# A change to a kernel

A Trainium2 kernel in raw Bass. Each change is traced through the code before it is run; then its result is given, and at the end why.

## The inputs

The reference program's inputs, by name, type and shape:

~~~text
L0_attn_a_x: float32 [4, 512, 128]
L0_attn_a_W1: float32 [128, 256]
L0_attn_a_b1: float32 [256]
L0_attn_a_W2: float32 [128, 256]
L0_attn_a_b2: float32 [256]
L0_attn_a_conv_w: float32 [256, 4]
L0_attn_a_conv_b: float32 [256]
L0_attn_a_A_log: float32 [256, 16]
L0_attn_a_x_proj_w: float32 [256, 96]
L0_attn_a_dt_proj_w: float32 [64, 256]
L0_attn_a_dt_proj_b: float32 [256]
L0_attn_a_D_skip: float32 [256]
L0_attn_a_Wo: float32 [256, 128]
L0_attn_a_bo: float32 [128]
L0_attn_b_Wqkv: float32 [384, 128]
L0_attn_b_bqkv: float32 [384]
L0_attn_b_Wd: float32 [128, 128]
L0_attn_b_bd: float32 [128]
L0_ffn_ln1_g: float32 [128]
L0_ffn_ln1_b: float32 [128]
L0_ffn_ln2_g: float32 [128]
L0_ffn_ln2_b: float32 [128]
L0_ffn_wq: float32 [128, 128]
L0_ffn_bq: float32 [128]
L0_ffn_wk: float32 [128, 128]
L0_ffn_bk: float32 [128]
L0_ffn_wv: float32 [128, 128]
L0_ffn_bv: float32 [128]
L0_ffn_wo: float32 [128, 128]
L0_ffn_bo: float32 [128]
L0_ffn_gate_w: float32 [128, 8]
L0_ffn_gate_b: float32 [8]
L0_ffn_w1: float32 [8, 128, 512]
L0_ffn_b1: float32 [8, 512]
L0_ffn_w2: float32 [8, 512, 128]
L0_ffn_b2: float32 [8, 128]
~~~

## The kernel

This version passes the check below. Parts that the changes do not touch are left out, as marked.

~~~python
from contextlib import ExitStack, contextmanager
import numpy as np
import concourse.bass as bass
import concourse.mybir as mybir
F32 = mybir.dt.float32
U32 = mybir.dt.uint32
BF16 = mybir.dt.bfloat16
ALU = mybir.AluOpType
ACT = mybir.ActivationFunctionType
AX = mybir.AxisListType
P = 128
B, S, H = 4, 512, 128
T = B * S
TPB = S // P
# ... lines 15 to 18 left out
NH, HD = 16, 8
E, F = 8, 512
# ... lines 21 to 124 left out
def mamba_phase(core, nc):
    sem, x_sb = core.sem, core.x
    with ExitStack() as ctx:
# ... lines 128 to 167 left out
        with nc.Block() as block:
# ... lines 169 to 261 left out
            def _(dve):
# ... lines 263 to 333 left out
                def add_output(b):
                    tiles = bass.ds(b * TPB, TPB)
                    dve.wait_ge(s["o_ps"], b + 1)
                    dve.wait_ge(s["bias_out"], B)
                    dve.sem_inc(s["passed"], 1)
                    nc.vector.tensor_tensor(x_sb[:, tiles, :], x_sb[:, tiles, :],
                                            ps[:, Y, :].rearrange("p (t h) -> p t h", t=TPB),
                                            ALU.add).then_inc(s["x_out"], 1)
# ... lines 342 to 373 left out
            def _(pe):
# ... lines 375 to 417 left out
                def first_rows(b):
                    for m in range(2):
                        pe.wait_ge(s["b_sb"], b * N_STATE + m + FREE["b_sb"])
                        spread(b, B_BANK, m).then_inc(s["b_ps"], 1)
                    pe.wait_ge(s["hC_out"], b * N_STATE + FREE["hC_out"])
                    spread(b, C_BANK, N_STATE).then_inc(s["c_ps"], 1)
# ... lines 424 to 472 left out
PARTS = 3
QK_ROWS = PARTS * PARTS * HD
SHIFT_ROWS = QK_ROWS + PARTS
HEAD_COLS = 32
GROUP = P // HEAD_COLS
GROUPS = NH // GROUP
# ... lines 479 to 496 left out
UNITS = NH * TPB
# ... lines 498 to 503 left out
def ffn_phase(core, nc, tag):
    x_sb, w = core.x, core.w
    rows_scr, y_scr = core.rows_scr[tag], core.y_scr
    q_scr, k_scr, m_scr = core.q_scr, core.k_scr, core.m_scr
    with ExitStack() as ctx:
# ... lines 509 to 542 left out
        first = sb("first", [P, TPB])
# ... lines 544 to 579 left out
        op_in = [[core.sem(f"{tag}op_in_{o}_{g}") for g in range(GROUPS)] for o in range(2)]
        xs_in = [core.sem(f"{tag}xs_in_{j}") for j in range(SLOTS)]
        def q_op(b, rows):
# ... lines 583 to 598 left out
        with nc.Block() as block:
# ... lines 600 to 794 left out
            def _(dve):
# ... lines 796 to 837 left out
                        nc.vector.tensor_copy(out[:, 0, :], minus).then_inc(s["m_split"], 1)
                    elif step == 1:
                        dve.wait_ge(s["m_split"], done + 1)
                        nc.vector.tensor_tensor(max_rest[:, :], minus, out[:, 0, :], ALU.subtract).then_inc(s["m_split"], 1)
                    elif step == 2:
                        dve.wait_ge(s["m_split"], done + 2)
                        nc.vector.tensor_copy(out[:, 1, :], max_rest[:, :]).then_inc(s["m_split"], 1)
                    elif step == 3:
                        dve.wait_ge(s["m_split"], done + 3)
                        nc.vector.tensor_tensor(max_rest[:, :], max_rest[:, :], out[:, 1, :], ALU.subtract).then_inc(s["m_split"], 1)
                    else:
                        dve.wait_ge(s["m_split"], done + 4)
                        nc.vector.tensor_copy(out[:, 2, :], max_rest[:, :]).then_inc(s["m_split"], 1)
# ... lines 851 to 1032 left out
                def stage(j):
                    own = dve.value_load(owner[0:1, j:j + 1], min_val=0, max_val=E - 1)
# ... lines 1035 to 1058 left out
            def _(pe):
# ... lines 1060 to 1083 left out
                def for_maximum(b, u):
                    hd, t, n = u // TPB, u % TPB, b * UNITS + u
# ... lines 1086 to 1102 left out
                def score(b, u):
# ... lines 1104 to 1111 left out
                    hd = g * GROUP + hh
# ... lines 1113 to 1238 left out
                pe.wait_ge(s["o_raw_out"], B * GROUPS)
# ... lines 1240 to 1246 left out
                        up(j + 1)
                    down(j)
BLK = 16
# ... lines 1250 to 1258 stand in the diff
    e_scr, z_scr, x_scr = core.e_scr, core.z_scr, core.x_scr
    with ExitStack() as ctx:
        def sb(name, shape, dt=F32):
# ... lines 1262 to 1274 left out
        q_op = sb("q_op", [SHIFT_ROWS, NH, S], BF16)
        k_op = sb("k_op", [SHIFT_ROWS, NH, S], BF16)
        v_raw = sb("v_raw", [P, 2, TPB, NH, HD])
        vn = sb("vn", [P, 4, NH, HD])
# ... lines 1279 to 1298 left out
        g_nat = sb("g_nat", [P, PADDED])
        a_nat = sb("a_nat", [P, PADDED])
        a_all = sb("a_all", [P, TPB, PADDED])
        gT = sb("gT", [P, 2, P])
        aT = sb("aT", [P, 2, P])
        names = ("passed set ones_in ln_stats ln_mv ln_var ln_rstd ln_done swapped rot1 rot2 rot3 prod_out split parts_stored "
                 "op_in bias_out m_split diff_out eii_out vn_out m_stored m_in sums_out z_out z_stored z_in e_stored e_in "
                 "zi_out blk_step x_stored x_in g_ps gT_sb gn_ps gn_sb at_ps at_sb an_ps an_sb "
                 "act_ps act_out dve_ps dve_out").split()
        s = {n: core.sem("d_" + n) for n in names}
        TILES_N = B * TPB
        OFF_GROUPS = [0, NH // 4, NH // 2, NH]
        DIAG_GROUPS = NH // 4
        GROUPS_OF = [DIAG_GROUPS + n for n in OFF_GROUPS]
        BLK_STEPS = 2 * BLK
        SPLIT_OPS = 2 * PARTS - 1
        SHIFT_OPS = SPLIT_OPS - 1
        def bt(n):
            return n // TPB, n % TPB
        def later_tiles(n):
            b, t = bt(n)
            return b * (TPB - 1) + t
        def rows_of(t):
            return slice(t * P, (t + 1) * P)
        def of_head(t, hd):
            return t[:, hd * HEAD_COLS:(hd + 1) * HEAD_COLS]
        def heads_of(half):
            return slice(half * NH // 2, (half + 1) * NH // 2)
        def own_cols(t, half):
            n = NH // 2 * HEAD_COLS
            pairs = t[:, half * n:(half + 1) * n + 2 * HD].rearrange("p (g r) -> p g r", g=2)
            return pairs[:, :, 0:n // 2].rearrange("p g (h c) -> p g h c", h=GROUP)[:, :, :, 0:HD]
        def by_group(t):
            return t.rearrange("p (g h) d -> p g h d", g=2)
        def step_bank(half):
            return ps[:, STEP[half], 0:P]
        def turn_bank(half):
            return ps[:, TURN[half], 0:P]
        def turned_cols(half):
            return turn_bank(half).rearrange("p (h c) -> p h c", h=GROUP)[:, :, 0:2 * HD].rearrange(
                "p h (g d) -> p g h d", g=2)
        def in_program(n):
            return 0 <= n < TILES_N
# ... lines 1342 to 1360 stand in the diff
            m = n + 3
            if not in_program(m):
# ... lines 1363 to 1371 stand in the diff
        def act_use(kind, n, i=0):
            act_place[kind, n, i] = len(act_place)
        def dve_use(kind, n, i=0):
            dve_place[kind, n, i] = len(dve_place)
        for n in range(-LEAD, TILES_N):
# ... lines 1377 to 1401 stand in the diff
        dve_use("output", TILES_N - 1)
        def in_act(kind, n, i=0):
            return act_place[kind, n, i] + 1
# ... lines 1405 to 1410 left out
        def all_scores(n):
            return in_act("score", n, GROUPS_OF[n % TPB] - 1)
        def own_block_scores(n):
            return in_act("score", n, DIAG_GROUPS - 1)
        def all_mt(n):
            return in_act("mt", n, len(MT_HOOKS) - 1)
        def previous_later(n):
            return n - 1 if (n - 1) % TPB else n - 2
        with nc.Block() as block:
            @block.gpsimd
            def _(pool):
# ... lines 1422 to 1431 left out
                def output_bias(b):
                    tiles = slice(b * TPB, (b + 1) * TPB)
                    pool.wait_ge(s["ln_done"], b + 1)
                    nc.gpsimd.tensor_tensor(x_sb[:, tiles, :], x_sb[:, tiles, :],
                                            row(core, "d_bd").unsqueeze(1).to_broadcast([P, TPB, H]),
                                            ALU.add).then_inc(s["bias_out"], 1)
# ... lines 1438 to 1442 left out
            def _(sp):
# ... lines 1444 to 1449 left out
                def operands(b):
                    if b >= 1:
                        sp.wait_ge(s["act_ps"], all_scores(b * TPB - 1))
                    sp.dma_start(q_op[0:QK_ROWS, :, :], query_rows(q_scr[b])).then_inc(s["op_in"], 16)
                    for i in range(PARTS):
                        sp.dma_start(k_op[rows_of_part(i), :, :], key_rows(k_scr[b])).then_inc(s["op_in"], 16)
                def shifts(n):
                    t = n % TPB
                    sp.wait_ge(s["m_split"], SHIFT_OPS * (n + 1))
                    sp.dma_start(m_scr[n].rearrange("j h s -> h j s"), max_part[:, :, :]).then_inc(s["m_stored"], 16)
                    sp.wait_ge(s["m_stored"], 16 * (n + 1))
                    sp.dma_start(q_op[QK_ROWS:SHIFT_ROWS, :, rows_of(t)], m_scr[n]).then_inc(s["m_in"], 16)
                def blocks_out(n):
                    sp.wait_ge(s["act_out"], own_block_scores(n))
                    for k in range(BLKS):
                        own = slice(k * BLK, (k + 1) * BLK)
                        sp.dma_start(e_scr[n, k].rearrange("h i j -> i h j"), e_nat[own, n % 3, :, own]).then_inc(s["e_stored"], 16)
                    sp.wait_ge(s["e_stored"], 16 * BLKS * (n + 1))
                    if n >= 1:
                        sp.wait_ge(s["blk_step"], BLK_STEPS * (n - 1) + 1)
                    sp.dma_start(e_blk[:, :, :], e_scr[n].rearrange("k h i j -> (k h) i j")).then_inc(s["e_in"], 16)
                def sums_out(n):
                    sp.wait_ge(s["act_out"], in_act("column", n))
                    sp.dma_start(z_scr[n].rearrange("k h i -> h k i"), zT[:, :].rearrange("h (k i) -> h k i", i=BLK)).then_inc(
                        s["z_stored"], 16)
                    sp.wait_ge(s["z_stored"], 16 * (n + 1))
                    if n >= 1:
                        sp.wait_ge(s["zi_out"], n)
                    sp.dma_start(z_blk[:, :], z_scr[n].rearrange("k h i -> (k h) i")).then_inc(s["z_in"], 16)
                def inverses(n):
# ... lines 1480 to 1482 left out
                    if n >= 2:
                        sp.wait_ge(s["at_ps"], 2 * BLKS * (n - 2) + 2)
                        sp.wait_ge(s["act_ps"], all_mt(n - 2))
                    for k in range(BLKS):
                        own = slice(k * BLK, (k + 1) * BLK)
                        sp.dma_start(xT[own, n % 2, :, own], x_scr[n, k].rearrange("h c i -> c h i")).then_inc(s["x_in"], 16)
# ... lines 1489 to 1505 left out
            def _(act):
                def turned_in(b):
# ... lines 1508 to 1510 left out
                    nc.scalar.copy(hT, act_bank("hT", b)).then_inc(s["act_out"], 1)
                def biased(b, i):
# ... lines 1513 to 1515 left out
                    nc.scalar.activation(qk[:, i, :], act_bank("qk", b, i), ACT.Identity,
                                         bias=vec(core, ("dbq", "dbk")[i])).then_inc(s["act_out"], 1)
                def own_exponential(n):
                    act.wait_ge(s["diff_out"], n + 1)
                    if n >= 4:
                        act.wait_ge(s["z_out"], n - 3)
                    nc.scalar.activation(eii[:, n % 4, :], diff[:, :], ACT.Exp, scale=SCALE).then_inc(s["eii_out"], 1)
                def exponential(n, i):
                    b, t = bt(n)
                    if i == 0 and n >= 3:
                        act.wait_ge(s["act_ps"], all_mt(n - 3))
                    if i == DIAG_GROUPS and b >= 1:
                        act.wait_ge(s["g_ps"], 2 * later_tiles(n - TPB))
                    act.wait_ge(s["act_ps"], in_act("score", n, i))
                    bank = act_bank("score", n, i)
                    if i < DIAG_GROUPS:
                        nc.scalar.activation(e_nat[:, n % 3, i * GROUP:(i + 1) * GROUP, :].rearrange("p h j -> p (h j)"), bank,
                                             ACT.Exp, scale=SCALE).then_inc(s["act_out"], 1)
                    else:
                        heads = NH // OFF_GROUPS[t]
                        g = i - DIAG_GROUPS
                        nc.scalar.activation(e_off[t][:, g * heads:(g + 1) * heads, :, :].rearrange("p h j i -> p (h j i)"),
                                             bank[:, 0:heads * t * P], ACT.Exp, scale=SCALE).then_inc(s["act_out"], 1)
                def multiplied(n, i):
                    act.wait_ge(s["act_ps"], in_act("mt", n, i))
                    nc.scalar.copy(mT[:, n % 2, i * GROUP:(i + 1) * GROUP, :].rearrange("p h i -> p (h i)"),
                                   act_bank("mt", n, i)).then_inc(s["act_out"], 1)
                def sums_leave(n):
                    act.wait_ge(s["act_ps"], in_act("sums", n))
                    if later_tiles(n) >= 2:
                        act.wait_ge(s["dve_ps"], in_dve("turned_sums", previous_later(n)))
                    nc.scalar.copy(z_off[:, :], act_bank("sums", n)[:, 0:P]).then_inc(s["act_out"], 1)
                def sums_turned(n):
                    act.wait_ge(s["act_ps"], in_act("column", n))
                    if n >= 1:
                        act.wait_ge(s["z_stored"], 16 * n)
                    nc.scalar.copy(zT[:, :], act_bank("column", n)[0:NH, 0:P]).then_inc(s["act_out"], 1)
                def beside(n, h):
                    m = maxima_done(n, h - 1)
                    if m is not None:
                        own_exponential(m)
                    for i in scores_in(n, h):
# ... lines 1558 to 1568 stand in the diff
                def turned(n, half, k):
                    act.wait_ge(s["an_ps"], 2 * (n * BLKS + k) + half + 1)
                    out = a_all[:, n % TPB, :] if k == TURNS else a_nat[:, :]
# ... lines 1572 to 1585 stand in the diff
            def _(dve):
                nc.vector.memset(xT_blk[:, :, :], 0.0).then_inc(s["set"], 1)
                nc.vector.memset(g_nat[:, :], 0.0).then_inc(s["set"], 1)
# ... lines 1589 to 1606 left out
                def normed(b):
                    dve.wait_ge(s["ln_rstd"], b + 1)
                    if b >= 1:
                        dve.wait_ge(s["dve_ps"], in_dve("own", b - 1))
# ... lines 1611 to 1620 left out
                def rotated(b, step):
                    if step == 0:
                        dve.wait_ge(s["act_out"], in_act("qk", b, 1))
# ... lines 1624 to 1639 left out
                def own_scores(b):
                    dve.wait_ge(s["dve_ps"], in_dve("own", b))
                    nc.vector.tensor_copy(sii[:, b % 2, :, :], dve_bank("own", b)[:, 0:TPB * NH].rearrange(
                        "p (t h) -> p t h", t=TPB)).then_inc(s["dve_out"], 1)
                def maximum(n, hd):
                    dve.wait_ge(s["dve_ps"], in_dve("maximum", n, hd))
                    nc.vector.tensor_reduce(row_min[:, n % 2, hd:hd + 1], dve_bank("maximum", n, hd)[:, 0:(n % TPB + 1) * P], AX.X,
                                            ALU.max, negate=True).then_inc(s["dve_out"], 1)
                def own_difference(n):
                    b, t = bt(n)
                    dve.wait_ge(s["dve_out"], max(in_dve("maximum", n, NH - 1), in_dve("own", b)))
                    if n >= 1:
                        dve.wait_ge(s["eii_out"], n)
                    nc.vector.tensor_tensor(diff[:, :], sii[:, b % 2, t, :], row_min[:, n % 2, :], ALU.add).then_inc(s["diff_out"], 1)
                def shift_split(n):
                    done = SHIFT_OPS * n
                    dve.wait_ge(s["dve_ps"], in_dve("turned_maxima", n))
                    if n >= 1:
                        dve.wait_ge(s["m_stored"], 16 * n)
                    turned = dve_bank("turned_maxima", n)[0:NH, 0:P]
                    nc.vector.tensor_copy(max_part[:, 0, :], turned).then_inc(s["m_split"], 1)
                    dve.wait_ge(s["m_split"], done + 1)
                    nc.vector.tensor_tensor(max_rest[:, :], turned, max_part[:, 0, :], ALU.subtract).then_inc(s["dve_out"], 1)
                def shift_rest(n):
                    done = SHIFT_OPS * n
                    dve.wait_ge(s["dve_out"], in_dve("turned_maxima", n))
                    nc.vector.tensor_copy(max_part[:, 1, :], max_rest[:, :]).then_inc(s["m_split"], 1)
                    dve.wait_ge(s["m_split"], done + 2)
                    nc.vector.tensor_tensor(max_rest[:, :], max_rest[:, :], max_part[:, 1, :], ALU.subtract).then_inc(s["m_split"], 1)
                    dve.wait_ge(s["m_split"], done + 3)
                    nc.vector.tensor_copy(max_part[:, 2, :], max_rest[:, :]).then_inc(s["m_split"], 1)
                def own_values(n):
                    b, t = bt(n)
                    dve.wait_ge(s["eii_out"], n + 1)
                    dve.wait_ge(s["dve_out"], in_dve("values", b))
                    nc.vector.tensor_tensor(vn[:, n % 4, :, :], v_raw[:, b % 2, t, :, :],
                                            eii[:, n % 4, :].unsqueeze(2).to_broadcast([P, NH, HD]), ALU.mult).then_inc(s["vn_out"], 1)
                def block_sums(n, g):
                    dve.wait_ge(s["act_out"], own_block_scores(n))
                    if n >= 1:
                        dve.wait_ge(s["act_ps"], in_act("column", n - 1))
                    heads = slice(g * GROUP, (g + 1) * GROUP)
                    nc.vector.tensor_reduce(z_col[:, heads], e_nat[:, n % 3, heads, :], AX.X, ALU.add).then_inc(s["sums_out"], 1)
                def own_sum(n):
                    dve.wait_ge(s["sums_out"], GROUPS * (n + 1))
                    dve.wait_ge(s["eii_out"], n + 1)
                    nc.vector.tensor_tensor(z_col[:, :], z_col[:, :], eii[:, n % 4, :], ALU.add).then_inc(s["z_out"], 1)
                def off_sum(n):
                    dve.wait_ge(s["z_out"], n + 1)
                    dve.wait_ge(s["dve_ps"], in_dve("turned_sums", n))
                    turned = dve_bank("turned_sums", n)[:, 0:P].rearrange("p (h c) -> p h c", h=GROUP)[:, :, 0:GROUPS]
                    nc.vector.tensor_tensor(z_col[:, :].rearrange("p (g h) -> p g h", g=GROUPS),
                                            z_col[:, :].rearrange("p (g h) -> p g h", g=GROUPS),
                                            turned.rearrange("p h g -> p g h"), ALU.add).then_inc(s["dve_out"], 1)
                def normalized(n):
                    dve.wait_ge(s["z_in"], 16 * (n + 1))
                    nc.vector.reciprocal(zi_blk[:, :], z_blk[:, :]).then_inc(s["zi_out"], 1)
                    dve.wait_ge(s["zi_out"], n + 1)
                    dve.wait_ge(s["e_in"], 16 * (n + 1))
                    nc.vector.tensor_tensor(m_blk[:, :, :], e_blk[:, :, :], zi_blk[:, :].unsqueeze(2).to_broadcast([P, BLK, BLK]),
                                            ALU.mult).then_inc(s["blk_step"], 1)
                def inverse_row(n, i):
                    done = BLK_STEPS * n
                    dve.wait_ge(s["blk_step"], done + 2 * i - 1)
                    nc.vector.tensor_tensor(prod[:, 0:i, 0:i], xT_blk[:, 0:i, 0:i],
                                            m_blk[:, i, 0:i].unsqueeze(1).to_broadcast([P, i, i]),
                                            ALU.mult).then_inc(s["blk_step"], 1)
                    dve.wait_ge(s["blk_step"], done + 2 * i)
                    nc.vector.tensor_reduce(xT_blk[:, 0:i, i], prod[:, 0:i, 0:i], AX.X, ALU.add).then_inc(s["blk_step"], 1)
                def inverse_scaled(n):
                    dve.wait_ge(s["blk_step"], BLK_STEPS * n + BLK_STEPS - 1)
                    if n >= 1:
                        dve.wait_ge(s["x_stored"], 16 * n)
# ... lines 1713 to 1721 stand in the diff
                        own_difference(m)
                        shift_split(m)
                        shift_rest(m)
                    m = maxima_done(n, h - 1)
                    if m is not None:
                        own_values(m)
# ... lines 1728 to 1756 stand in the diff
                        rotated(b, h)
                def add_output(n):
# ... lines 1759 to 1784 stand in the diff
                    dve.wait_ge(s["at_sb"], 2 * BLKS * n + 2)
                def added(n, half, k):
                    own = slice(k * BLK, (k + 1) * BLK)
                    dve.wait_ge(s["at_ps"], 2 * (n * BLKS + k) + half + 1)
# ... lines 1789 to 1803 stand in the diff
                def act_free(kind, n, i=0):
                    if act_place[kind, n, i] >= 2:
                        pe.wait_ge(s["act_out"], act_place[kind, n, i] - 1)
# ... lines 1807 to 1811 left out
                def turn_in(b):
                    pe.wait_ge(s["ln_done"], b + 1)
                    bank = act_free("hT", b)
                    for t in range(TPB):
                        last = nc.tensor.transpose(bank[:, rows_of(t)], xh[:, t, :], core.ident[:, :])
                    last.then_inc(s["act_ps"], 1)
                def project_values(b):
                    pe.wait_ge(s["act_out"], in_act("hT", b))
                    bank = dve_free("values", b)
                    for t in range(TPB):
                        last = nc.tensor.matmul(bank[:, rows_of(t)], hT[:, rows_of(t)], w["d_wqkv"][:, 2 * H:3 * H],
                                                start=True, stop=True)
                    last.then_inc(s["dve_ps"], 1)
                def project(b, i):
                    pe.wait_ge(s["act_out"], in_act("hT", b))
                    nc.tensor.matmul(act_free("qk", b, i), w["d_wqkv"][:, i * H:(i + 1) * H], hT,
                                     start=True, stop=True).then_inc(s["act_ps"], 1)
                def own_scores(b):
                    pe.wait_ge(s["prod_out"], b + 1)
                    bank = dve_free("own", b)
                    for t in range(TPB):
                        last = nc.tensor.matmul(bank[:, t * NH:(t + 1) * NH], swap[:, 0, rows_of(t)], w["head_sum"],
                                                start=True, stop=True)
                    last.then_inc(s["dve_ps"], 1)
                def for_maximum(n, hd):
                    b, t = bt(n)
                    cols = (t + 1) * P
                    if t == 0 and hd == 0:
                        pe.wait_ge(s["op_in"], 16 * (1 + PARTS) * (b + 1))
                    bank = dve_free("maximum", n, hd)
                    nc.tensor.matmul(bank[:, 0:cols], q_op[0:QK_ROWS, hd, rows_of(t)], k_op[0:QK_ROWS, hd, 0:cols],
                                     start=True, stop=False)
                    nc.tensor.matmul(bank[:, rows_of(t)], w["ident_b"], w["mask_up"],
                                     start=False, stop=True).then_inc(s["dve_ps"], 1)
                def turn_maxima(n):
                    pe.wait_ge(s["dve_out"], in_dve("maximum", n, NH - 1))
                    nc.tensor.transpose(dve_free("turned_maxima", n)[0:NH, 0:P], row_min[:, n % 2, :],
                                        core.ident[:, :]).then_inc(s["dve_ps"], 1)
                def score(n, i):
                    b, t = bt(n)
                    if i == 0:
                        pe.wait_ge(s["m_in"], 16 * (n + 1))
                        if n == 0:
                            pe.wait_ge(s["ones_in"], 16)
                    bank = act_free("score", n, i)
                    own = rows_of(t)
                    if i < DIAG_GROUPS:
                        nc.tensor.matmul(bank, w["ident_b"], w["mask_diag4"], start=True, stop=False)
                        for hh in range(GROUP):
                            hd = i * GROUP + hh
                            last = nc.tensor.matmul(bank[:, hh * P:(hh + 1) * P], q_op[:, hd, own], k_op[:, hd, own],
                                                    start=False, stop=(hh == GROUP - 1))
                    else:
                        heads = NH // OFF_GROUPS[t]
                        g = i - DIAG_GROUPS
                        for hh in range(heads):
                            hd = g * heads + hh
                            for j in range(t):
                                c = (hh * t + j) * P
                                last = nc.tensor.matmul(bank[:, c:c + P], k_op[:, hd, rows_of(j)], q_op[:, hd, own],
                                                        start=True, stop=True)
                    last.then_inc(s["act_ps"], 1)
                def sums(n):
                    t = n % TPB
                    pe.wait_ge(s["act_out"], all_scores(n))
                    bank = act_free("sums", n)
                    for g in range(GROUPS):
                        for j in range(t):
                            for hh in range(GROUP):
                                last = nc.tensor.matmul(bank[hh * HEAD_COLS:(hh + 1) * HEAD_COLS, 0:P], w["ones_at"][:, g, :],
                                                        e_off[t][:, g * GROUP + hh, j, :], start=(g == 0 and j == 0),
                                                        stop=(g == GROUPS - 1 and j == t - 1))
                    last.then_inc(s["act_ps"], 1)
                def turn_sums(n):
                    pe.wait_ge(s["act_out"], in_act("sums", n))
                    nc.tensor.transpose(dve_free("turned_sums", n)[:, 0:P], z_off[:, :], core.ident[:, :]).then_inc(
                        s["dve_ps"], 1)
                def turn_column(n):
                    if n % TPB:
                        pe.wait_ge(s["dve_out"], in_dve("turned_sums", n))
                    else:
                        pe.wait_ge(s["z_out"], n + 1)
                    nc.tensor.transpose(act_free("column", n)[0:NH, 0:P], z_col[:, :], core.ident[:, :]).then_inc(
                        s["act_ps"], 1)
                def multiplied(n, i):
                    if i == 0:
                        pe.wait_ge(s["x_in"], 16 * BLKS * (n + 1))
                    bank = act_free("mt", n, i)
                    for hh in range(GROUP):
                        hd = i * GROUP + hh
                        last = nc.tensor.matmul(bank[:, hh * P:(hh + 1) * P], e_nat[:, n % 3, hd, :], xT[:, n % 2, hd, :],
# ... lines 1903 to 1911 stand in the diff
                        turn_maxima(m)
                    for i in scores_in(n, h):
                        score(n + 3, i)
                    for m, hd in maxima_in(n, h):
# ... lines 1916 to 1929 stand in the diff
                def head(half, gl, hh):
                    return (2 * half + gl) * GROUP + hh
                def side_by_side(half, lhs, rhs, rows, cols, done):
                    for gl in range(2):
                        for hh in range(GROUP):
                            hd = head(half, gl, hh)
                            last = nc.tensor.matmul(ps[hh * HEAD_COLS:(hh + 1) * HEAD_COLS, STEP[half], cols],
                                                    of_head(lhs[rows, :], hd), rhs(hd), start=(gl == 0), stop=(gl == 1))
                    last.then_inc(done, 1)
                def turn_half(half, src, done):
                    nc.tensor.transpose(turn_bank(half), src[:, half, :], core.ident[:, :]).then_inc(done, 1)
# ... lines 1941 to 1946 left out
                def from_earlier(n, half):
                    t = n % TPB
                    pe.wait_ge(s["an_sb"], 2 * BLKS * n - 1 + half)
                    for gl in range(2):
                        for j in range(t):
                            for hh in range(GROUP):
                                hd = head(half, gl, hh)
                                last = nc.tensor.matmul(
                                    ps[hh * HEAD_COLS:(hh + 1) * HEAD_COLS, STEP[half], 0:P],
                                    of_head(a_all[:, j, :], hd), e_off[t][:, hd, j, :],
                                    start=(gl == 0 and j == 0), stop=(gl == 1 and j == t - 1))
                    last.then_inc(s["g_ps"], 1)
                def inverse(n, half):
                    pe.wait_ge(s["gn_sb"], 2 * n + half + 1)
                    side_by_side(half, g_nat[:, :], lambda hd: xT[:, n % 2, hd, :], slice(0, P), slice(0, P), s["at_ps"])
                def product(n, half, k):
                    pe.wait_ge(s["an_sb"], 2 * (n * BLKS + k - 1) + half + 1)
                    own = slice(k * BLK, (k + 1) * BLK)
                    rows = slice(0, k * BLK)
                    side_by_side(half, a_nat[:, :], lambda hd: mT[rows, n % 2, hd, own], rows, own, s["at_ps"])
                def turned(n, half, k):
                    pe.wait_ge(s["at_sb"], 2 * (n * BLKS + k) + half + 1)
                    if n >= 1 and k == 0:
                        pe.wait_ge(s["an_sb"], 2 * BLKS * n - 1 + half)
                    turn_half(half, aT, s["an_ps"])
                pe.wait_ge(s["set"], 5)
                for n in range(-LEAD, TILES_N):
                    if n >= 0:
                        if n % TPB:
                            for half in range(2):
# ... lines 1977 to 2000 stand in the diff
                        turned(n, 1, TURNS)
                output(TILES_N - 1)
def store_phase(core, nc):
# ... lines 2004 to 2020 left out
def build(nc, arrays, layers=(0, 1, 2, 3)):
    core = Core()
    with ExitStack() as ctx:
# ... lines 2024 to 2041 left out
        core.q_scr = nc.dram_tensor("q_scr", [B, PARTS, HD, NH, S], BF16, kind="Internal").ap()
        core.k_scr = nc.dram_tensor("k_scr", [B, HD, PARTS, NH, S], BF16, kind="Internal").ap()
# ... lines 2044 to 2046 left out
        core.m_scr = nc.dram_tensor("m_scr", [B, PARTS, NH * TPB, P], BF16, kind="Internal").ap()
# ... lines 2048 to 2074 left out
~~~

## The check

Each version is built for the chip and then run in the instruction-level simulator with its race detector on. The run must end, and the outputs must be finite and agree with the reference within bounds. A version can fail by a data race, a semaphore race, a deadlock, NaN or inf, wrong values, a read of memory that it has not written, or a refusal by the build. The simulator fills memory that was never written with NaN and refuses most reads of bytes that still belong to an earlier tile. The race detector takes semaphore waits and drains, with what follows from them, as order. Queue order serves between TensorE's matmuls and transposes, except in the row-tile case below; on another engine it does not order a compute instruction's write after an earlier compute instruction's read, whatever the distance. It also counts as data races, when nothing orders them, two engines on one PSUM bank and 32-partition quadrant, reads included; two matmuls from different row tiles of one tiling mode into one bank and quadrant; and two Pool instructions in which different Q7 cores both read or both write the same 16 partitions, the cores being counted from each operand's start partition. A wait on an engine's compute instruction covers its earlier compute instructions. Most reads of SBUF or PSUM bytes last written under another tensor's name are refused, padding included.

## Change 1, to the kernel above

~~~diff
--- before.py
+++ after.py
@@ -1250,9 +1250,10 @@
 BLKS = P // BLK
 TURNS = BLKS - 1
 PADDED = NH * HEAD_COLS + 2 * HD
-HOOKS = 2 * TURNS
+HOOKS = 3 + 2 * TURNS
 LEAD = 6
-MT_HOOKS = (9, 10, 11, 12)
+INVERSE_ROWS = {10: (1, 2), 11: (3, 4), 12: (5, 6), 13: (7, 8), 14: (9, 10), 15: (11, 12, 13), 16: (14, 15)}
+MT_HOOKS = (11, 12, 13, 14)
 def delta_phase(core, nc):
     x_sb, w = core.x, core.w
     q_scr, k_scr, m_scr = core.q_scr, core.k_scr, core.md_scr
@@ -1342,19 +1343,17 @@
         def maxima_in(n, h):
             first, second = n + 3, n + 4
             if in_program(first) and first % TPB == 0 and 1 <= h <= 3:
-                return [(first, hd) for hd in ((0, 6), (6, 12), (12, NH))[h - 1:h] for hd in range(*hd)]
-            if in_program(second) and second % TPB == 1 and 6 <= h <= 9:
-                return [(second, hd) for hd in range(4 * (h - 6), 4 * (h - 5))]
-            if in_program(second) and second % TPB >= 2 and 2 <= h <= 9:
-                return [(second, hd) for hd in range(2 * (h - 2), 2 * (h - 1))]
+                return [(first, hd) for hd in range(*((0, 6), (6, 11), (11, NH))[h - 1])]
+            if in_program(second) and second % TPB == 1 and 5 <= h <= 9:
+                return [(second, hd) for hd in range(*((0, 3), (3, 6), (6, 9), (9, 12), (12, NH))[h - 5])]
+            if in_program(second) and second % TPB >= 2 and h <= 9:
+                return [(second, hd) for hd in (range(h, h + 1) if h < 4 else range(2 * h - 4, 2 * h - 2))]
             return []
         def maxima_done(n, h):
             first, second = n + 3, n + 4
-            if in_program(first) and first % TPB == 0 and h == 5:
+            if in_program(first) and first % TPB == 0 and h == 4:
                 return first
-            if in_program(second) and second % TPB == 1 and h == 11:
-                return second
-            if in_program(second) and second % TPB >= 2 and h == 11:
+            if in_program(second) and second % TPB >= 1 and h == 10:
                 return second
             return None
         def scores_in(n, h):
@@ -1363,9 +1362,10 @@
                 return []
             t = m % TPB
             if t == 0:
-                return [h - 10] if 10 <= h else []
-            each = 1 if t == 1 else 2
-            return list(range(each * h, min(each * (h + 1), GROUPS_OF[t])))
+                return [h - 12] if 12 <= h < 16 else []
+            if t == 1:
+                return [h] if h < GROUPS_OF[t] else []
+            return list(range(2 * h, min(2 * (h + 1), GROUPS_OF[t])))
         def starts_in(n, lead):
             return (n + lead) // TPB if in_program(n + lead) and (n + lead) % TPB == 0 else None
         act_place, dve_place = {}, {}
@@ -1377,25 +1377,25 @@
             if n >= 1:
                 dve_use("output", n - 1)
             for h in range(HOOKS):
-                if in_program(n + 2) and (n + 2) % TPB and h == 3:
+                if in_program(n + 2) and (n + 2) % TPB and h == 4:
                     dve_use("turned_sums", n + 2)
-                if starts_in(n, 4) is not None and h == 6:
+                if starts_in(n, 4) is not None and h == 7:
                     dve_use("own", starts_in(n, 4))
                 if maxima_done(n, h) is not None:
                     dve_use("turned_maxima", maxima_done(n, h))
                 for m, hd in maxima_in(n, h):
                     dve_use("maximum", m, hd)
-                if starts_in(n, LEAD) is not None and h == 13:
+                if starts_in(n, LEAD) is not None and h == 15:
                     dve_use("values", starts_in(n, LEAD))
                 for i in scores_in(n, h):
                     act_use("score", n + 3, i)
                 if in_program(n + 1) and h in MT_HOOKS:
                     act_use("mt", n + 1, MT_HOOKS.index(h))
-                if in_program(n + 2) and (n + 2) % TPB and h == 0:
+                if in_program(n + 2) and (n + 2) % TPB and h == 1:
                     act_use("sums", n + 2)
-                if in_program(n + 2) and h == 5:
+                if in_program(n + 2) and h == 6:
                     act_use("column", n + 2)
-                if starts_in(n, LEAD) is not None and h == 12:
+                if starts_in(n, LEAD) is not None and h == 14:
                     act_use("hT", starts_in(n, LEAD))
                 if starts_in(n, 5) is not None and h in (0, 1):
                     act_use("qk", starts_in(n, 5), h)
@@ -1558,11 +1558,11 @@
                         exponential(n + 3, i)
                     if in_program(n + 1) and h in MT_HOOKS:
                         multiplied(n + 1, MT_HOOKS.index(h))
-                    if in_program(n + 2) and (n + 2) % TPB and h == 0:
+                    if in_program(n + 2) and (n + 2) % TPB and h == 1:
                         sums_leave(n + 2)
-                    if in_program(n + 2) and h == 5:
+                    if in_program(n + 2) and h == 6:
                         sums_turned(n + 2)
-                    if starts_in(n, LEAD) is not None and h == 12:
+                    if starts_in(n, LEAD) is not None and h == 14:
                         turned_in(starts_in(n, LEAD))
                     if starts_in(n, 5) is not None and h in (0, 1):
                         biased(starts_in(n, 5), h)
@@ -1572,14 +1572,16 @@
                     nc.scalar.copy(own_cols(out, half), turned_cols(half)).then_inc(s["an_sb"], 1)
                 act.wait_ge(s["set"], 5)
                 for n in range(-LEAD, TILES_N):
+                    for h in range(3):
+                        beside(n, h)
                     if n >= 0:
                         turned(n, 0, 0)
                         turned(n, 1, 0)
                     for k in range(1, BLKS):
-                        beside(n, 2 * (k - 1))
+                        beside(n, 2 * k + 1)
                         if n >= 0:
                             turned(n, 0, k)
-                        beside(n, 2 * (k - 1) + 1)
+                        beside(n, 2 * k + 2)
                         if n >= 0:
                             turned(n, 1, k)
             @block.vector
@@ -1713,9 +1715,9 @@
                     nc.vector.tensor_tensor(xz_blk[:, :, :], xT_blk[:, :, :], zi_blk[:, :].unsqueeze(2).to_broadcast([P, BLK, BLK]),
                                             ALU.mult).then_inc(s["blk_step"], 1)
                 def beside(n, h):
-                    if in_program(n + 2) and (n + 2) % TPB and h == 3:
+                    if in_program(n + 2) and (n + 2) % TPB and h == 4:
                         off_sum(n + 2)
-                    if starts_in(n, 4) is not None and h == 6:
+                    if starts_in(n, 4) is not None and h == 7:
                         own_scores(starts_in(n, 4))
                     m = maxima_done(n, h)
                     if m is not None:
@@ -1728,29 +1730,27 @@
                     for m, hd in maxima_in(n, h):
                         maximum(m, hd)
                     if in_program(n + 2):
-                        if h <= 1:
-                            block_sums(n + 2, 2 * h)
-                            block_sums(n + 2, 2 * h + 1)
-                        if h == 2:
+                        if h < GROUPS:
+                            block_sums(n + 2, h)
+                        if h == GROUPS - 1:
                             own_sum(n + 2)
-                        if h == 9:
+                        if h == 10:
                             normalized(n + 2)
-                        if h >= 9:
-                            for i in range(1 + 3 * (h - 9), 1 + 3 * (h - 8)):
-                                inverse_row(n + 2, i)
-                        if h == 13:
+                        for i in INVERSE_ROWS.get(h, ()):
+                            inverse_row(n + 2, i)
+                        if h == HOOKS - 1:
                             inverse_scaled(n + 2)
                     b = starts_in(n, LEAD)
                     if b is not None:
-                        if h == 3:
+                        if h == 4:
                             norm_stats(b)
-                        if h == 4:
+                        if h == 5:
                             norm_moments(b)
-                        if h == 5:
+                        if h == 6:
                             norm_variance(b)
-                        if h == 10:
+                        if h == 11:
                             normed(b)
-                        if h == 13:
+                        if h == 15:
                             values(b)
                     b = starts_in(n, 4)
                     if b is not None and h <= 4:
@@ -1759,26 +1759,23 @@
                     dve.wait_ge(s["dve_ps"], in_dve("output", n))
                     dve.wait_ge(s["bias_out"], n // TPB + 1)
                     nc.vector.tensor_tensor(x_sb[:, n, :], x_sb[:, n, :], dve_bank("output", n)[:, 0:P], ALU.add).then_inc(s["dve_out"], 1)
-                def starts(n):
-                    if n % TPB == 0:
-                        dve.wait_ge(s["vn_out"], n + 1)
-                        if n >= 1:
-                            dve.wait_ge(s["at_ps"], 2 * BLKS * (n - 1) + 2)
-                        for half in range(2):
-                            nc.vector.tensor_copy(own_cols(g_nat[:, :], half),
-                                                  by_group(vn[:, n % 4, heads_of(half), :])).then_inc(s["gn_sb"], 1)
-                    else:
-                        earlier = 2 * (later_tiles(n) - 1)
-                        for half in range(2):
-                            dve.wait_ge(s["g_ps"], earlier + half + 1)
-                            nc.vector.tensor_copy(gT[:, half, :], step_bank(half)).then_inc(s["gT_sb"], 1)
-                        dve.wait_ge(s["vn_out"], n + 1)
-                        for half in range(2):
-                            dve.wait_ge(s["gn_ps"], earlier + half + 1)
-                            nc.vector.tensor_tensor(own_cols(g_nat[:, :], half), turned_cols(half),
-                                                    by_group(vn[:, n % 4, heads_of(half), :]), ALU.add).then_inc(s["gn_sb"], 1)
-                    if n >= 1:
-                        add_output(n - 1)
+                def earlier_out(n):
+                    for half in range(2):
+                        dve.wait_ge(s["g_ps"], 2 * (later_tiles(n) - 1) + half + 1)
+                        nc.vector.tensor_copy(gT[:, half, :], step_bank(half)).then_inc(s["gT_sb"], 1)
+                def right_side(n):
+                    dve.wait_ge(s["vn_out"], n + 1)
+                    if n % TPB == 0 and n >= 1:
+                        dve.wait_ge(s["at_ps"], 2 * BLKS * (n - 1) + 2)
+                    for half in range(2):
+                        own = by_group(vn[:, n % 4, heads_of(half), :])
+                        if n % TPB == 0:
+                            nc.vector.tensor_copy(own_cols(g_nat[:, :], half), own).then_inc(s["gn_sb"], 1)
+                        else:
+                            dve.wait_ge(s["gn_ps"], 2 * (later_tiles(n) - 1) + half + 1)
+                            nc.vector.tensor_tensor(own_cols(g_nat[:, :], half), turned_cols(half), own, ALU.add).then_inc(
+                                s["gn_sb"], 1)
+                def first_rows(n):
                     for half in range(2):
                         dve.wait_ge(s["at_ps"], 2 * BLKS * n + half + 1)
                         nc.vector.tensor_copy(aT[:, half, :], step_bank(half)).then_inc(s["at_sb"], 1)
@@ -1789,15 +1786,24 @@
                     nc.vector.tensor_tensor(aT[:, half, own], ps[:, STEP[half], own], aT[:, half, own],
                                             ALU.add).then_inc(s["at_sb"], 1)
                 for n in range(-LEAD, TILES_N):
+                    if n >= 0 and n % TPB:
+                        earlier_out(n)
+                    if n >= 1:
+                        add_output(n - 1)
+                    beside(n, 0)
                     if n >= 0:
-                        starts(n)
+                        right_side(n)
+                    beside(n, 1)
+                    if n >= 0:
+                        first_rows(n)
+                    beside(n, 2)
                     for k in range(1, BLKS):
                         if n >= 0:
                             added(n, 0, k)
-                        beside(n, 2 * (k - 1))
+                        beside(n, 2 * k + 1)
                         if n >= 0:
                             added(n, 1, k)
-                        beside(n, 2 * (k - 1) + 1)
+                        beside(n, 2 * k + 2)
                 add_output(TILES_N - 1)
             @block.tensor
             def _(pe):
@@ -1903,9 +1909,9 @@
                                                 start=True, stop=True)
                     last.then_inc(s["act_ps"], 1)
                 def beside(n, h):
-                    if in_program(n + 2) and (n + 2) % TPB and h == 3:
+                    if in_program(n + 2) and (n + 2) % TPB and h == 4:
                         turn_sums(n + 2)
-                    if starts_in(n, 4) is not None and h == 6:
+                    if starts_in(n, 4) is not None and h == 7:
                         own_scores(starts_in(n, 4))
                     m = maxima_done(n, h)
                     if m is not None:
@@ -1916,14 +1922,14 @@
                         for_maximum(m, hd)
                     if in_program(n + 1) and h in MT_HOOKS:
                         multiplied(n + 1, MT_HOOKS.index(h))
-                    if in_program(n + 2) and (n + 2) % TPB and h == 0:
+                    if in_program(n + 2) and (n + 2) % TPB and h == 1:
                         sums(n + 2)
-                    if in_program(n + 2) and h == 5:
+                    if in_program(n + 2) and h == 6:
                         turn_column(n + 2)
                     if starts_in(n, LEAD) is not None:
-                        if h == 12:
+                        if h == 14:
                             turn_in(starts_in(n, LEAD))
-                        if h == 13:
+                        if h == 15:
                             project_values(starts_in(n, LEAD))
                     if starts_in(n, 5) is not None and h in (0, 1):
                         project(starts_in(n, 5), h)
@@ -1977,24 +1983,29 @@
                                 from_earlier(n, half)
                         if n >= 1:
                             output(n - 1)
-                        if n % TPB:
-                            for half in range(2):
-                                pe.wait_ge(s["gT_sb"], 2 * (later_tiles(n) - 1) + half + 1)
-                                turn_half(half, gT, s["gn_ps"])
-                        pe.wait_ge(s["act_out"], all_mt(n))
+                    beside(n, 0)
+                    if n >= 0 and n % TPB:
+                        for half in range(2):
+                            pe.wait_ge(s["gT_sb"], 2 * (later_tiles(n) - 1) + half + 1)
+                            turn_half(half, gT, s["gn_ps"])
+                    beside(n, 1)
+                    if n >= 0:
                         inverse(n, 0)
                         inverse(n, 1)
+                    beside(n, 2)
+                    if n >= 0:
                         turned(n, 0, 0)
                         turned(n, 1, 0)
+                        pe.wait_ge(s["act_out"], all_mt(n))
                         product(n, 0, 1)
                     for k in range(1, BLKS):
                         if n >= 0 and k > 1:
                             turned(n, 1, k - 1)
-                        beside(n, 2 * (k - 1))
+                        beside(n, 2 * k + 1)
                         if n >= 0:
                             turned(n, 0, k)
                             product(n, 1, k)
-                        beside(n, 2 * (k - 1) + 1)
+                        beside(n, 2 * k + 2)
                         if n >= 0 and k + 1 < BLKS:
                             product(n, 0, k + 1)
                     if n >= 0:
~~~

### Trace

1. The diff, in order.
   - Constants: `HOOKS` 14 to 17, new `INVERSE_ROWS`, `MT_HOOKS` (11..14).
   - `maxima_in`, `maxima_done`, `scores_in`: new hook numbers.
   - Place tables: turned_sums h4, own h7, values h15, sums h1, column h6, hT h14.
   - ACT: the same hooks. Three `beside` calls come before `turned(n, ., 0)`, and later calls use 2k+1 and 2k+2.
   - DVE: hooks moved, `block_sums` one group per hook. `starts` is split into `earlier_out`, `right_side` and `first_rows`, touching gT, g_nat, aT and the STEP and TURN banks.
   - PE: the same hooks. Besides sit between gT turn, inverse and first turn, and the `all_mt(n)` wait moves from before `inverse` to before `product(n, 0, 1)`.

2. Hook coverage. Hooks 0, 1, 2 are called directly. k=1 gives 3 and 4, k=4 gives 9 and 10, and k=7 gives 15 and 16. `range(HOOKS)` is 0..16, so all three engines and the tables visit the same hooks once.

3. Maxima coverage. t=0: 0-5, 6-10, 11-15 at h 1..3. t=1: 3+3+3+3+4 at h 5..9. t>=2: heads 0..3 at h 0..3, then h=4 gives 4,5 and h=9 gives 14,15. Each makes 16. `maxima_done` is 4 for the first kind and 10 for the others, after the last maximum. For n%4==1 both kinds occur in one iteration, with no overlap.

4. Scores. `GROUPS_OF` is [4, 8, 12, 20]. t=0 gives i=0..3 at h 12..15; t=1 gives 0..7; t=2 gives 0..11 by h=5; t=3 gives 0..19 by h=9. All groups are issued once.

5. Do places agree with issue order? The DVE-bank table lists output, then per hook turned_sums, own, turned_maxima, maximum, values. PE issues `output(n - 1)` before `beside(n, 0)` and keeps that order inside a hook. DVE runs `add_output(n - 1)` before `beside(n, 0)`, then off_sum, own_scores, split, maxima, values. At n%4==1, h=4, turned_sums precedes turned_maxima on both. The ACT-bank table lists score, mt, sums, column, hT, qk, and PE and ACT both follow it. The counts match.

6. Inverse rows. `normalized` at h=10 increments blk_step once; rows 1..15 over h 10..16 add 30, giving 31; `inverse_scaled` at h=16 waits for BLK_STEPS*n + 31. Row i waits for done + 2i - 1: row 1 for 1, row 8 for 15, row 15 for 29. Exact. Could `normalized` overwrite zi_blk or m_blk while the previous tile's last DVE reads run? Its z_in wait goes back through SP and the ACT column copy to PE's `turn_column`, which waits on off_sum (h4) or own_sum (h3) of this iteration, both after the previous h16. Ordered.

7. z_col. `block_sums` at h 0..3 waits for `in_act("column", n - 1)`. `own_sum` at h=3 comes after the fourth block_sums in that hook and waits for 4(n+1). `off_sum` at h=4 waits for z_out. PE turns sums at h4, after ACT's `sums_leave` at h1; column at h6 follows. These are all forward waits.

8. Does moving the `all_mt(n)` wait expose `inverse`? It reads `xT[:, n % 2, ...]` and g_nat, not mT. PE's own `multiplied(n, 0)` in iteration n-1 waited for x_in of 16*BLKS*(n+1), so xT has landed. g_nat is covered by gn_sb. The first mT reader is `product(n, 0, 1)`, and the wait stands directly before it.

9. STEP banks. `from_earlier` writes; DVE copies to gT; `inverse` writes next. Its gn_sb wait names a DVE instruction later than both gT copies, so reads precede the write. For t=0 the last readers are the previous tile's `added(., ., 7)`, which the at_sb wait in `turned(n-1, ., 7)` covers. `product` follows `turned(n, ., 0)`, whose at_sb wait covers the first_rows reads.

10. TURN banks. gT transposes follow `from_earlier`, which waits for an_sb 2*BLKS*n - 1 + half, so ACT's k=7 read is over. `turned(n, ., 0)` waits for at_sb, later on DVE than right_side's reads. For t=0 the k==0 an_sb wait remains.

11. g_nat, gT, aT. `right_side` at n%4==0 waits for at_ps 2*BLKS*(n-1)+2, so the previous inverse has read g_nat; other tiles wait for gn_ps, issued later on PE than that inverse. gT is rewritten after g_ps, later on PE than the old gT transposes. aT is rewritten after at_ps of inverse(n), which PE issues after the previous tile's turns and output.

12. vn. Does `own_values(n + 4)` at h=11 overwrite vn[n % 4] while `right_side(n)` reads it? Queue order would not serve on DVE. It waits for eii_out n+5; ACT's own_exponential waited for diff_out n+5, made by `own_difference` at h=10, after right_side. A DVE completion covers its earlier ones. Closed.

13. row_min at the new h=0 maxima. `maximum(n + 4, 0)` reuses the slot of n+2. PE's transpose of n+2 is earlier on PE; DVE's own_difference read is covered by PE's dve_out waits, since 16 maxima of n+3 have passed since. Closed by dve_ps.

14. ACT writes moved ahead of `turned`. e_nat[n % 3] at h0 waits for all_mt(n), issued at n-1, h14. e_off writes wait for g_ps of tile n-1, issued in the previous iteration. mT at h 11..14 waits for act_ps, later on PE than the tile n-1 products.

15. Deadlock. Iteration start: PE besides 0..2 need ACT and DVE besides 0..2, which ACT now does first. DVE right_side needs gn_ps, which PE issues after beside 0; first_rows needs inverse, which needs gn_sb. `product` needs ACT's turned after its beside 2. No cycle. At h=0 the DVE-bank waits reach no further than add_output(n-1), already run before DVE's beside 0.

16. SP's issue loop is left out. Dependencies tested against it: the first shift moves 5 to 4, column 5 to 6, the second shift 11 to 10, normalized 9 to 10. A blocks_out placed before or after the second shift finishes either way, since its blk_step wait needs only DVE h10, and DVE's split waits only for the preceding store. Sums at h6 still precede z_in's use at h10. Operands wait for scores ending at h9, needed at the next iteration's h1. The forms of `rotated` and `normed` are partly unseen, though their relative order is kept.

17. Forecast: no fault found. The riskiest new access is `inverse` reading xT and writing STEP before the old mt wait; `pe.wait_ge(s["gn_sb"], 2 * n + half + 1)` and the x_in wait in `multiplied` close it. Remaining doubt lies in the unseen SP order.

Verdict before the run: it passes the check (chance of passing: 86 in 100).

### Result

The version failed with a semaphore race.

~~~text
SemaphoreRace: SP (I-6769) increments semaphore 124:d_m_in from 16 to 32 and is not ordered after PE (I-11635)'s wait for it >= 16, which can be met by SP (I-6765) (incremented it to 16) and also by this update: on hardware the wait may pass after either.
~~~

## Trying a fix

PE's I-11635 is `score(0, 0)` waiting for `m_in` 16, met by `shifts(0)`'s I-6765; I-6769 is `shifts(1)` raising it to 32. In iteration -3, `turn_maxima(1)` now runs at h=10 and `score(0, 0)` at h=12; before, they stood at 11 and 10. So tile 1's shifts neither depend on that wait nor wait for tile 0's `m_in` increment. Every first tile of a batch repeats this. `x_in` has the same reordering: in iteration -1, `multiplied(0, 0)` moved to h=11, behind the last maxima turn, while `inverse_scaled(1)` needs nothing later from PE, so `inverses(1)` is likely not ordered after its wait either. A repair can order each increment after the counted ones or the wait. Waiting on SP for the preceding tiles' transfers supplies this and keeps every new hook.

~~~diff
--- before.py
+++ after.py
@@ -1456,4 +1456,6 @@
                 def shifts(n):
                     t = n % TPB
+                    if n >= 1:
+                        sp.wait_ge(s["m_in"], 16 * n)
                     sp.wait_ge(s["m_split"], SHIFT_OPS * (n + 1))
                     sp.dma_start(m_scr[n].rearrange("j h s -> h j s"), max_part[:, :, :]).then_inc(s["m_stored"], 16)
@@ -1484,4 +1486,6 @@
                         sp.wait_ge(s["at_ps"], 2 * BLKS * (n - 2) + 2)
                         sp.wait_ge(s["act_ps"], all_mt(n - 2))
+                    if n >= 1:
+                        sp.wait_ge(s["x_in"], 16 * BLKS * n)
                     for k in range(BLKS):
                         own = slice(k * BLK, (k + 1) * BLK)
~~~

Each new `m_in` or `x_in` increment now follows the full count of the preceding tiles, so PE's smaller wait is safe even when PE arrives late. SP waits only for transfers it has already issued, so no cycle arises, and no memory or count changes. The remaining risk is a further ordering that the moved hooks removed elsewhere, likely in SP code that is left out. Chance of passing: 83 in 100.

The patched version passed the check.

The run confirms the `m_in` wait, which cures the reported race; the patched version was not run on a chip. The `x_in` wait was not tested alone, and its need is a guess at left-out lines of `inverses` and SP's loop, so it may be more order than needed. The patch keeps every hook but gives up overlap: since the `m_in` wait precedes the `m_scr[n]` store, that store too now awaits the preceding tile's load.

## Why change 1 failed

An increment that a `wait_ge` did not count is safe when ordered after that wait, or after the increments it counted. Before the change the first held: PE's wait stood ahead of the transpose from which DVE's split and SP's next shift follow. Nothing printed supplied the second.

The Trainium skill's DMA page warns that two DMAs in flight on one semaphore can fill each other's count. The destination has 3 partitions, so at least 13 of each 16 come at once.

The trace in hindsight. Step 16 is where the trace went wrong. It set down "the second shift 11 to 10" and asked only whether the waits finish: "A blocks_out placed before or after the second shift finishes either way". That tests deadlock; whether a later increment can come before an earlier wait was not asked.

Step 8 concludes "so xT has landed" from the `x_in` wait in `multiplied`, and step 17 leans on the same wait. For tile 0 that inference needs the increments of `inverses(1)` to be ordered after the wait or after those of `inverses(0)`, and the trace checked neither order.

Steps 3 and 4 already held both hook numbers. Set against the removed lines `[h - 10] if 10 <= h` and `h == 11`, they show the order reversed.

Step 17 put the remaining doubt in the unseen SP order. The decisive order was PE's own, between `turn_maxima` and `score`, and it is printed, as are the waits in `shifts`, which were on `m_split` and `m_stored` only. The patched version adds the missing one there.

To carry over. When a change moves pipeline hooks, check for each semaphore and each wait on it that every increment which the wait does not count is still ordered after the wait, or after the increments that the wait counts, besides checking that every wait can be met. Here the uncounted increment was that of the next tile's DMA.
